# A change to a kernel

A Trainium2 kernel in raw Bass. Each change is traced through the code before it is run; then its result is given, and at the end why.

## The inputs

From the reference program:

~~~python
kernel_name = 'mk_macaron_d2_jaxref_r8_daa5a9'
~~~

The reference program's inputs, by name, type and shape:

~~~text
L0_attn_q: float32 [16, 256, 128]
L0_attn_w_qs: float32 [128, 1024]
L0_attn_w_ks: float32 [128, 1024]
L0_attn_w_vs: float32 [128, 1024]
L0_attn_w_rel_pos_k: float32 [192, 1024]
L0_attn_rel_embed_bias: float32 [1, 8, 1, 128]
L0_attn_rel_pos_bias: float32 [1, 8, 1, 128]
L0_attn_w_out: float32 [1024, 128]
L0_attn_b_out: float32 [128]
L0_ffn_wqkv: float32 [2, 128, 1536]
L0_ffn_q_scale: float32 [2, 64]
L0_ffn_k_scale: float32 [2, 64]
L0_ffn_wo: float32 [2, 512, 128]
L0_ffn_ln_g: float32 [2, 128]
L0_ffn_ln_b: float32 [2, 128]
L0_ffn_w1: float32 [2, 128, 682]
L0_ffn_b1: float32 [2, 682]
L0_ffn_w2: float32 [2, 341, 128]
L0_ffn_b2: float32 [2, 128]
L1_attn_in_w: float32 [128, 512]
L1_attn_in_b: float32 [512]
L1_attn_conv_w: float32 [4, 1, 256]
L1_attn_conv_b: float32 [256]
L1_attn_A: float32 [256, 16]
L1_attn_Dp: float32 [256]
L1_attn_B_w: float32 [256, 16]
L1_attn_B_b: float32 [16]
L1_attn_C_w: float32 [256, 16]
L1_attn_C_b: float32 [16]
L1_attn_dt_w: float32 [256, 256]
L1_attn_dt_b: float32 [256]
L1_attn_out_w: float32 [256, 128]
L1_attn_out_b: float32 [128]
L1_ffn_centroids: float32 [64, 128]
L1_ffn_expert_biases: float32 [64]
L1_ffn_Ws_up: float32 [128, 64]
L1_ffn_Ws_down: float32 [64, 128]
L1_ffn_W_up: float32 [64, 128, 64]
L1_ffn_W_down: float32 [64, 64, 128]
~~~

## The kernel

This version passes the check below. Parts that the changes do not touch are left out, as marked.

~~~python
import math
from contextlib import ExitStack
import numpy as np
import concourse.bass as bass
from concourse import mybir
F32 = mybir.dt.float32
BF16 = mybir.dt.bfloat16
ALU = mybir.AluOpType
ACT = mybir.ActivationFunctionType
AX = mybir.AxisListType.X
BATCH, SEQ, DIM = 16, 256, 128
GROUP_SEQS = 2
TOK = GROUP_SEQS * SEQ
TILES = TOK // 128
GROUPS = BATCH // GROUP_SEQS
DEPTH, LH, LD, WINDOW = 2, 8, 64, 64
INNER = LH * LD
HID = 341
HC = [(c * 128, min(128, HID - c * 128)) for c in range(3)]
AH, AD, REL = 8, 128, 192
EXPERTS, EF, TOP_K = 64, 64, 8
PAIRS = EXPERTS // 2
CH, STATES, CONV = 256, 16, 4
NEG = -3.0e38
class Signal:
    def __init__(self, sem):
        self.sem, self.n = sem, 0
# ... lines 28 to 34 left out
        self.engine = engine
# ... lines 36 to 44 left out
    b.ident = sb("ident", [128, 128])
    b.ident_bf = sb("ident_bf", [128, 128], BF16)
# ... lines 47 to 49 left out
    b.minus_half = sb("minus_half", [128, 1])
# ... lines 51 to 60 left out
    b.rows = sb("rows", [128, TILES, 128])
# ... lines 62 to 78 left out
    b.A = sb("A", [128, 2, STATES])
# ... lines 80 to 85 left out
    b.psum = ctx.enter_context(nc.psum_tensor("psum", [128, 8 * 512], F32))
# ... lines 87 to 89 left out
def bank(b, i, n=1):
    return b.psum[:, i * 512:(i + n) * 512]
def vec(b, name, n=128):
    at = b.vec_at[name]
# ... lines 94 to 96 left out
        self.b, self.at = b, 0
    def __call__(self, columns, dt=F32):
# ... lines 99 to 105 left out
    carve.at = WORK - STAGED
    return (carve(2 * 512).rearrange("p (c n) -> p c n", c=2), carve(2 * AH * AD).rearrange("p (c n) -> p c n", c=2),
            carve(DIM)[0:EXPERTS])
def weights(nc, b, A):
    with ExitStack() as ctx:
        sem = lambda name: ctx.enter_context(nc.semaphore(name))
        loaded, zeroed, products = sem("weights_loaded"), sem("rows_zeroed"), sem("setup_products")
# ... lines 113 to 125 left out
        row = lambda ap: ap.rearrange("(a p) -> a p", a=1)
# ... lines 127 to 138 left out
        for c, (at, n) in enumerate(HC):
# ... lines 140 to 240 left out
    def __init__(self, nc, b, sem, buffers=None):
# ... lines 242 to 245 left out
    def tensor(self, pe, src, banks, steps=(0, 1)):
        b = self.b
        if 0 in steps:
            self.nc.tensor.matmul(bank(b, banks[0]), b.centre_w[:], src, start=True, stop=True).then_inc(self.centred, 1)
        if 1 in steps:
            pe.wait_ge(self.squared, 1)
            self.nc.tensor.matmul(bank(b, banks[1]), b.mean_w[:], self.sq, start=True, stop=True).then_inc(self.variance, 1)
    def vector(self, dve, dst, banks, steps=(0, 1)):
        if 1 in steps:
            dve.wait_ge(self.inverse, 1)
            self.nc.vector.tensor_tensor(dst, self.rstd, bank(self.b, banks[0]), ALU.mult).then_inc(self.done, 1)
    def scalar(self, act, banks, steps=(0, 1)):
        b, s = self.b, self.nc.scalar
        if 0 in steps:
            act.wait_ge(self.centred, 1)
            s.activation(self.sq, bank(b, banks[0]), ACT.Square).then_inc(self.squared, 1)
        if 1 in steps:
            s.preload_act_table_set("natural_log_exp_and_others")
            act.wait_ge(self.variance, 1)
            s.activation(self.rstd, bank(b, banks[1]), ACT.Ln, bias=b.eps[:]).then_inc(self.logged, 1)
            act.wait_ge(self.logged, 1)
            s.activation(self.rstd, self.rstd, ACT.Exp, scale=-0.5).then_inc(self.inverse, 1)
# ... lines 268 to 273 left out
        def sem(name):
            self.held.append(self.ctx.enter_context(self.nc.semaphore(f"{prefix}_{name}", num=self.first + len(self.held))))
            return self.held[-1]
# ... lines 277 to 325 left out
        self.at = {"tensor": 0, "scalar": 0, "vector": 0, "gpsimd": 0, "sync": 0}
    def steps(self, part, n, upto):
        first = self.at[part]
        last = max(first, upto) if upto else first + n
        last = min(last, self.guest.STEPS) if self.guest else first
        self.at[part] = last
        return range(first, last)
    def tensor(self, pe, n=1, upto=None):
        for k in self.steps("tensor", n, upto):
            self.guest.tensor(pe, k)
    def scalar(self, act, n=1, upto=None):
        for k in self.steps("scalar", n, upto):
            self.guest.scalar(act, k)
    def vector(self, dve, n=1, upto=None):
        for k in self.steps("vector", n, upto):
            self.guest.vector(dve, k)
# ... lines 342 to 367 left out
class Experts:
    BESIDE = ((6,), 7)
    ALONE = ((5, 6, 0), 7)
    SLOTS = 4
    PRELUDE = 5
    STEPS = PRELUDE + PAIRS + 3
# ... lines 374 to 425 left out
    def scalar(self, act, k):
        nc, b = self.nc, self.b
        if k < 2:
            self.norm.scalar(act, self.norm_banks, steps=(k,))
        elif k == 2:
            act.wait_ge(self.chain, 1)
            nc.scalar.activation(self.prob[:], self.aff[:], ACT.Exp, scale=-1.0).then_inc(self.negated, 1)
        elif self.PRELUDE <= k <= self.PRELUDE + PAIRS:
            p = k - self.PRELUDE
            rows = 128 if p < PAIRS else EF
            if p == 0:
                act.wait_ge(self.stored, 16)
            act.wait_ge(self.up, p + 1)
            nc.scalar.activation(self.tanh_h[p % self.turns][0:rows], bank(b, self.ups[p % self.turns])[0:rows], ACT.Tanh, scale=0.5).then_inc(self.tanh, 1)
# ... lines 440 to 442 left out
        slot = p % self.SLOTS
# ... lines 444 to 508 left out
    beside = Beside(Experts(nc, b, sems.stage(f"{name}_experts"), carve, weight_rows, alone=not early) if late else None)
# ... lines 510 to 517 left out
    beside = Beside(StateSpace(nc, b, sems.stage("ssm"), carve, scratch[1], alone=not early) if late else None)
# ... lines 519 to 522 left out
class StateSpace:
# ... lines 524 to 526 left out
    C_SLOTS = 5
    STEPS = PRELUDE + SCANS + 2 + 2
# ... lines 529 to 532 left out
        self.dt_in, self.exped, self.plus_one, self.logged = (
            sem("dt_input_ready"), sem("softplus_exp"), sem("softplus_sum"), sem("softplus_log"))
# ... lines 535 to 538 left out
        self.spread_b, self.decay, self.driven, self.scanned, self.weighted, self.added = (
            sem("b_spread"), sem("decay_ready"), sem("drive_ready"), sem("scanned"), sem("weighted_ready"), sem("state_added"))
# ... lines 541 to 546 left out
        at = 2 * GROUP_SEQS * width
# ... lines 548 to 554 left out
        self.sums = (b.y[:], b.rows[:].rearrange("p t d -> p (t d)"))
# ... lines 556 to 634 left out
    def load_c(self, queue, n):
        slot = n % self.C_SLOTS
# ... lines 637 to 661 left out
    def vector(self, dve, k):
# ... lines 663 to 667 left out
        elif k == 3:
            steps = Chain(dve, self.conv_steps)
            for c in range(2):
                dve.wait_ge(self.z_ready, c + 1)
                dst = self.conv[:, c].rearrange("p (s n) -> p s n", s=GROUP_SEQS)
# ... lines 673 to 680 left out
        elif k == 4:
            bc, rest, high, mid, parts = self.bc, self.rest, self.high, self.mid, self.parts
            split = Chain(dve, self.split_steps)
# ... lines 684 to 707 left out
        elif 0 <= j <= self.SCANS + 1:
            if j == 0:
                dve.wait_ge(self.u_ready, 1)
            if 1 <= j <= self.SCANS:
# ... lines 712 to 717 left out
                for q in range(GROUP_SEQS):
                    at = slice(q * SEQ, (q + 1) * SEQ)
# ... lines 720 to 738 left out
def attn_stage(nc, b, sem, scratch, beside, space):
# ... lines 740 to 743 left out
    s_ready, summed, maxed, exped, inverted, normed = (sem("scores_ready"), sem("scores_summed"), sem("scores_maxed"), sem("scores_exped"),
# ... lines 745 to 747 left out
    carve.at = space
    v_sb = carve(TILES * AH * AD).rearrange("p (t n) -> p t n", t=TILES)
    two = lambda n: [carve(n) for _ in range(2)]
    q_e, q_p, k_t = two(TOK), carve(TOK), two(TOK)
    pos = carve(TILES * SEQ).rearrange("p (t k) -> p t k", t=TILES)
    probs = [t.rearrange("p (t k) -> p t k", t=TILES) for t in two(TILES * SEQ)]
# ... lines 754 to 756 left out
    neg_max, sums, inv = (carve(2 * TILES).rearrange("p (a t) -> p a t", a=2) for _ in range(3))
    half = AH * AD // 2
    DIST_BANKS, SCORE_BANKS, TURN_BANKS = (2, 0, 1, 2), (6, 7), (1, 0)
    ROUNDS = AH + 2
# ... lines 761 to 763 left out
    with nc.Block() as block:
        @block.tensor
        def _(pe):
# ... lines 767 to 782 left out
            def heads(h):
# ... lines 784 to 789 left out
            def project(h):
                pe.wait_ge(o_copied, h + 1)
                nc.tensor.matmul(bank(b, 3), b.w_out[:, h], o_t, start=h == 0, stop=h == AH - 1).then_inc(projected, 1)
# ... lines 793 to 800 left out
            def distances(h, tiles):
# ... lines 802 to 804 left out
                for t in tiles:
                    if t == 3:
                        pe.wait_ge(p_copied, TILES * h + 1)
                    first = 128 if t % 2 == 0 else 0
                    nc.tensor.matmul(bank(b, DIST_BANKS[t])[:, 0:384], q_p[:, t * 128:(t + 1) * 128],
                                     b.rel_k[:, h, first:first + 384], start=True, stop=True).then_inc(p_ready, 1)
            def scores(h):
                pe.wait_ge(k_copied, h + 1)
                for s in range(GROUP_SEQS):
                    for t in range(2):
                        at = (2 * s + t) * 128
                        ins = nc.tensor.matmul(bank(b, SCORE_BANKS[s])[:, t * SEQ:(t + 1) * SEQ], q_e[h % 2][:, at:at + 128],
                                               k_t[h % 2][:, s * SEQ:(s + 1) * SEQ], start=True, stop=True)
                    ins.then_inc(s_ready, 1)
# ... lines 819 to 852 left out
        def _(sp):
            for h in range(AH):
                slot = h % 2
# ... lines 856 to 867 left out
        def _(act):
# ... lines 869 to 878 left out
            def queries_keys(h):
# ... lines 880 to 882 left out
                if h >= 2:
                    act.wait_ge(s_ready, GROUP_SEQS * (h - 1))
                scale = AD ** -0.5
                nc.scalar.activation(q_p, bank(b, 6), ACT.Identity, bias=vec(b, ("rel_pos", h)), scale=scale)
                nc.scalar.activation(q_e[h % 2], bank(b, 6), ACT.Identity, bias=vec(b, ("rel_embed", h)), scale=scale).then_inc(q_biased, 1)
                act.wait_ge(k_ready, h + 1)
                nc.scalar.copy(k_t[h % 2], bank(b, 7)).then_inc(k_copied, 1)
# ... lines 890 to 895 left out
            def exps(h):
                for s in range(GROUP_SEQS):
                    act.wait_ge(maxed, GROUP_SEQS * h + s + 1)
                    for t in range(2 * s, 2 * s + 2):
                        ins = nc.scalar.activation(probs[h % 2][:, t, :], probs[h % 2][:, t, :], ACT.Exp, bias=neg_max[:, h % 2, t:t + 1],
                                                   accum_out=sums[:, h % 2, t:t + 1])
                    ins.then_inc(exped, 1)
            def normalise(h):
                act.wait_ge(inverted, h + 1)
                for s in range(GROUP_SEQS):
                    for t in range(2 * s, 2 * s + 2):
                        ins = nc.scalar.activation(probs[h % 2][:, t, :], probs[h % 2][:, t, :], ACT.Identity, scale=inv[:, h % 2, t:t + 1])
# ... lines 908 to 912 left out
            for i in range(ROUNDS):
                if 1 <= i <= AH:
                    exps(i - 1)
# ... lines 916 to 927 left out
        def _(dve):
# ... lines 929 to 933 left out
            for n in range(1, 2 * TILES, 2):
# ... lines 935 to 937 left out
                v.tensor_copy(v_sb[:, n // 2, half:], bank(b, n % 4)).then_inc(v_copied_v, 1)
            beside.vector(dve)
            def sums_and_maxima(h):
# ... lines 941 to 943 left out
                for s in range(GROUP_SEQS):
                    n = GROUP_SEQS * h + s
                    dve.wait_ge(s_ready, n + 1)
                    pair = probs[h % 2][:, 2 * s:2 * s + 2, :]
                    v.tensor_tensor(pair, bank(b, SCORE_BANKS[s]).rearrange("p (t k) -> p t k", t=2),
                                    pos[:, 2 * s:2 * s + 2, :], ALU.add).then_inc(summed, 1)
                    dve.wait_ge(summed, n + 1)
                    v.tensor_reduce(neg_max[:, h % 2, 2 * s:2 * s + 2], pair, AX, ALU.max, negate=True).then_inc(maxed, 1)
# ... lines 952 to 957 left out
            for i in range(ROUNDS):
# ... lines 959 to 964 left out
                if 1 <= i <= AH:
                    dve.wait_ge(exped, GROUP_SEQS * i)
                    v.reciprocal(inv[:, (i - 1) % 2], sums[:, (i - 1) % 2]).then_inc(inverted, 1)
# ... lines 968 to 974 left out
            v.scalar_tensor_tensor(out=b.x[:], in0=bank(b, 3), scalar=vec(b, ("b_out", 0)), in1=b.x[:], op0=ALU.add, op1=ALU.add)
def norm_block(nc, b, sem, src, dst, beside):
    norm = Norm(nc, b, sem)
    with nc.Block() as block:
# ... lines 979 to 989 left out
        def _(dve):
            norm.vector(dve, dst, (0, 1), steps=(0,))
            beside.vector(dve, upto=2)
            norm.vector(dve, dst, (0, 1), steps=(1,))
def ffn_stage(nc, b, stage_sem, beside, space, transfers):
    prefixed = lambda prefix: (lambda name: stage_sem(f"{prefix}_{name}"))
    norm_block(nc, b, prefixed("entry"), b.x[:], b.y[:], beside)
# ... lines 997 to 1013 stand in the diff
        self.o_copied_a, self.o_copied_v, self.mixed = sem("heads_copied_scalar"), sem("heads_copied_vector"), sem("mixed")
        self.y_ready, self.mixed_shifted, self.centred, self.h_squared = sem("y_ready"), sem("mixed_shifted"), sem("centred"), sem("hidden_squared")
        self.variance, self.logged, self.inverse, self.normed, self.affine = (
            sem("variance_ready"), sem("log_variance_ready"), sem("rstd_ready"), sem("normed"), sem("affine_done"))
        self.hidden, self.gelu, self.gated, self.out, self.y_done = sem("hidden_ready"), sem("gelu_ready"), sem("gated"), sem("down_ready"), sem("pass_done")
        carve = Carve(b)
        carve.at = space
        two = lambda n: [carve(n) for _ in range(2)]
# ... lines 1022 to 1039 stand in the diff
    def project_tensor(self, pe, i, k):
        nc, b = self.nc, self.b
        l, cols = self.where(i)
        if k == 0:
            pe.wait_ge(self.rows_shifted, i + 1)
        for n in (2 * k, 2 * k + 1):
            out = bank(b, 4 + n % 2)
            if 10 * i + n >= 2:
                pe.wait_ge(self.evicted, 10 * i + n - 1)
            if k < 3:
                t, part = n // 3, n % 3
                at = cols.start + t * 128
# ... lines 1052 to 1060 stand in the diff
                ins.then_inc(self.projected, 1)
    def project_scalar(self, act, i, k):
        s, b = self.nc.scalar, self.b
        raw, tile = self.raw, 2 * i
        for n in (2 * k, 2 * k + 1):
            src = bank(b, 4 + n % 2)
            act.wait_ge(self.projected, 10 * i + n + 1)
            if k < 3:
                t, part = n // 3, n % 3
                if part == 2:
# ... lines 1071 to 1093 stand in the diff
            v.tensor_tensor(c8, r8, table(2 * k, 0, LD), ALU.mult)
            v.tensor_tensor(s8[:, :, 0:32], r8[:, :, 32:64], table(2 * k + 1, 0, 32), ALU.mult)
# ... lines 1096 to 1139 stand in the diff
        if i >= 0:
# ... lines 1141 to 1214 stand in the diff
        dve.wait_ge(self.o_ready, self.GROUPS * i + (2, 6)[t])
        v.reciprocal(sums, sums).then_inc(self.inverted, 1)
        dve.wait_ge(self.inverted, tile + 1)
        if i >= 1:
# ... lines 1219 to 1237 stand in the diff
        one, two = (bank(b, n) for n in self.mix_banks(i))
        if k == 0:
# ... lines 1240 to 1246 stand in the diff
                    ins = nc.tensor.transpose((one, two)[t][:, j * 128:(j + 1) * 128], self.heads[:, t, j * 128:(j + 1) * 128], b.ident[:])
                ins.then_inc(self.o_turned, 1)
        elif k == 1:
            pe.wait_ge(self.o_copied_a, i + 1)
# ... lines 1251 to 1254 left out
        elif k == 2:
            pe.wait_ge(self.mixed_shifted, i + 1)
            nc.tensor.matmul(two[:, 0:SEQ], b.centre_w[:], b.xn[:, cols], start=True, stop=True).then_inc(self.centred, 1)
# ... lines 1258 to 1260 left out
        elif k <= 5:
            pe.wait_ge(self.affine, i + 1)
            for c in ((0, 1), (2,))[k - 4]:
                at, rows = HC[c]
                if c == 2:
                    pe.wait_ge(self.gated, 3 * i + 1)
                for side, first in enumerate((at + HID, at)):
                    ins = nc.tensor.matmul((one, two)[c % 2][0:rows, side * SEQ:(side + 1) * SEQ], b.w1[:, l, first:first + rows], b.sq[:, cols],
                                           start=True, stop=True)
                ins.then_inc(self.hidden, 1)
        else:
            pe.wait_ge(self.gated, 3 * i + 2)
            for c in range(3):
                rows = HC[c][1]
                if c == 2:
                    pe.wait_ge(self.gated, 3 * i + 3)
                ins = nc.tensor.matmul(two[:, 0:SEQ], b.w2[0:rows, l, c], self.k_t[i % 2][0:rows, c], start=c == 0, stop=c == 2)
            ins.then_inc(self.out, 1)
    def mix_scalar(self, act, i, k):
        s, b = self.nc.scalar, self.b
        l, cols = self.where(i)
        one, two = (bank(b, n) for n in self.mix_banks(i))
        if k == 0:
            act.wait_ge(self.o_turned, 2 * i + 1)
            s.copy(self.o_t[:, :, 0:128], one.rearrange("p (j n) -> p j n", j=4)).then_inc(self.o_copied_a, 1)
        elif k == 2:
            act.wait_ge(self.centred, i + 1)
            s.activation(b.sq[:, cols], two[:, 0:SEQ], ACT.Square).then_inc(self.h_squared, 1)
        elif k == 3:
            s.preload_act_table_set("natural_log_exp_and_others")
            act.wait_ge(self.variance, i + 1)
            s.activation(b.rstd[:, cols], one[:, 0:SEQ], ACT.Ln, bias=b.eps[:]).then_inc(self.logged, 1)
            act.wait_ge(self.logged, i + 1)
            s.activation(b.rstd[:, cols], b.rstd[:, cols], ACT.Exp, scale=-0.5).then_inc(self.inverse, 1)
        elif k in (4, 5):
            for c in ((0, 1), (2,))[k - 4]:
                rows = HC[c][1]
                act.wait_ge(self.hidden, 3 * i + c + 1)
                s.activation(self.q_t[i % 2][0:rows, c], (one, two)[c % 2][0:rows, 0:SEQ], ACT.Gelu,
                             bias=vec(b, (("b1_gate", c), l), rows)).then_inc(self.gelu, 1)
    def shift(self, dve, cols):
        b, v = self.b, self.nc.vector
        first, last = cols.start, cols.stop
        v.tensor_copy(b.xn[0:64, cols], b.y[0:64, cols])
        v.memset(b.xn[64:128, first:first + 1], 0.0)
        return v.tensor_copy(b.xn[64:128, first + 1:last], b.y[64:128, first:last - 1])
    def mix_vector(self, dve, i, k):
        v, b = self.nc.vector, self.b
        l, cols = self.where(i)
        one, two = (bank(b, n) for n in self.mix_banks(i))
        y = b.y[:, cols]
        if k == 0:
            dve.wait_ge(self.o_turned, 2 * i + 2)
            v.tensor_copy(self.o_t[:, :, 128:256], two.rearrange("p (j n) -> p j n", j=4)).then_inc(self.o_copied_v, 1)
        elif k == 1:
            dve.wait_ge(self.mixed, i + 1)
            v.tensor_tensor(y, y, one[:, 0:SEQ], ALU.add).then_inc(self.y_ready, 1)
            dve.wait_ge(self.y_ready, i + 1)
            self.shift(dve, cols).then_inc(self.mixed_shifted, 1)
        elif k == 3:
            dve.wait_ge(self.inverse, i + 1)
            v.tensor_tensor(b.xn[:, cols], b.rstd[:, cols], two[:, 0:SEQ], ALU.mult).then_inc(self.normed, 1)
            dve.wait_ge(self.normed, i + 1)
            v.tensor_scalar(b.sq[:, cols], b.xn[:, cols], vec(b, ("ln_g", l)), vec(b, ("ln_b", l)), ALU.mult, ALU.add).then_inc(self.affine, 1)
        elif k in (4, 5):
            for c in ((0, 1), (2,))[k - 4]:
                rows = HC[c][1]
                dve.wait_ge(self.gelu, 3 * i + c + 1)
                v.scalar_tensor_tensor(out=self.k_t[i % 2][0:rows, c], in0=(one, two)[c % 2][0:rows, SEQ:2 * SEQ], scalar=vec(b, (("b1_value", c), l), rows),
                                       in1=self.q_t[i % 2][0:rows, c], op0=ALU.add, op1=ALU.mult).then_inc(self.gated, 1)
        elif k == 6:
            dve.wait_ge(self.out, i + 1)
            v.scalar_tensor_tensor(out=y, in0=two[:, 0:SEQ], scalar=vec(b, ("b2", l)), in1=y, op0=ALU.add, op1=ALU.add).then_inc(self.y_done, 1)
            dve.wait_ge(self.y_done, i + 1)
            if l < DEPTH - 1:
# ... lines 1336 to 1417 stand in the diff
            @block.vector
# ... lines 1419 to 1457 stand in the diff
                    sp.dma_start(dst, src).then_inc(transfers[1], 16)
                beside.sync(sp)
def hand_over(nc, b, sem):
# ... lines 1461 to 1465 left out
def build_program(nc, A, out):
    with ExitStack() as ctx:
# ... lines 1468 to 1471 left out
        dst = out.rearrange("b n d -> (b n) d")
        sems = Semaphores(nc)
        def stages(g, early, late):
            load = lambda beside: load_tokens(nc, b, sems.stage("load"), src, g, beside)
            first_and_third(nc, b, sems, "first", A["weight_rows"], early, late, load if early else None,
# ... lines 1477 to 1481 left out
            if late:
                store_tokens(nc, b, sems.stage("store"), dst, g - 1, early)
# ... lines 1484 to 1487 left out
        with nc.Fori(1, GROUPS) as g:
            stages(g, True, True)
        stages(GROUPS, False, True)
def constants():
# ... lines 1492 to 1495 left out
    wide = p[:, None] + 64 - np.arange(192)[None, :]
    mask = np.concatenate([np.where((d >= 0) & (d <= WINDOW), 0.0, NEG) for d in (near, wide)], axis=1).astype(f)
    half = np.arange(0, LD, 2, dtype=f)
    inv_freq = (f(1.0) / f(10000.0) ** (half / f(LD))).astype(f)
    t = np.arange(SEQ, dtype=f)
    freqs = np.concatenate([t[:, None] * inv_freq[None, :]] * 2, axis=1).astype(f)
    base = ((half + f(0.4 * LD)) / f(1.4 * LD)).astype(f)
    power = ((t - SEQ // 2) / f(WINDOW // 2)).astype(f)
    scale = np.concatenate([base[None, :] ** power[:, None]] * 2, axis=1).astype(f)
    sign = np.where(np.arange(LD) < LD // 2, -1.0, 1.0).astype(f)
    cos, sin = np.cos(freqs), np.sin(freqs) * sign
    rope = np.stack([cos * scale * 8, sin * scale * 8, cos / scale, sin / scale]).astype(f)
    rope = rope.reshape(4, 2, 128, LD).transpose(2, 0, 1, 3)
# ... lines 1509 to 1520 left out
    probs = np.where(absd > 0, np.exp((conc - 1.0) * log_d - rate * absd - log_norm), 0.0) + 1e-8
    feat_gamma = probs / probs.max(axis=-1, keepdims=True)
# ... lines 1523 to 1526 left out
    return {"const_ident": np.eye(128, dtype=f), "const_fold32": fold32, "const_mask": mask,
# ... lines 1528 to 1532 left out
    arrays, A = {}, {}
# ... lines 1534 to 1536 left out
        A[name] = nc.dram_tensor(f"in_{name}", a.shape, mybir.dt.from_np(a.dtype), kind="ExternalInput").ap()
# ... lines 1538 to 1544 left out
~~~

## The check

Each version is built for the chip and then run in the instruction-level simulator with its race detector on. The run must end, and the outputs must be finite and agree with the reference within bounds. A version can fail by a data race, a semaphore race, a deadlock, NaN or inf, wrong values, a read of memory that it has not written, or a refusal by the build. The simulator fills memory that was never written with NaN and refuses most reads of bytes that still belong to an earlier tile.

## Change 1, to the kernel above

~~~diff
--- before.py
+++ after.py
@@ -997,17 +997,13 @@
     LocalFfn(nc, b, prefixed("passes"), space).run(beside, transfers)
 class LocalFfn:
     PASSES = DEPTH * GROUP_SEQS
-    PROJECT, ATTEND, MIX = 5, 8, 7
     GROUPS = 6
-    SLOT_HEADS = (0, 2, 1, 3)
-    UNIT_OF = (0, 1, 2, 2, 3, 3)
-    LAST_OF = (0, 1, 3, 5)
     def __init__(self, nc, b, sem, space):
         self.nc, self.b = nc, b
         self.rows_shifted, self.projected, self.evicted = sem("rows_shifted"), sem("projected"), sem("projections_evicted")
         self.squared, self.summed, self.clipped, self.inv_norm = sem("qk_squared"), sem("squares_summed"), sem("sums_clipped"), sem("inverse_norms")
-        self.split, self.k_split, self.added, self.k_added, self.rotated = (
-            sem("query_parts_ready"), sem("key_parts_ready"), sem("query_parts_added"), sem("key_parts_added"), sem("rotated"))
+        self.split, self.k_split, self.added, self.k_added, self.q_rotated, self.k_rotated = (
+            sem("query_parts_ready"), sem("key_parts_ready"), sem("query_parts_added"), sem("key_parts_added"), sem("queries_rotated"), sem("keys_rotated"))
         self.zeroed, self.s_ready, self.maxed, self.exped = sem("weights_zeroed"), sem("scores_ready"), sem("scores_maxed"), sem("scores_exped")
         self.p_turned, self.p_copied_a, self.p_copied_v = sem("probs_turned"), sem("probs_copied_scalar"), sem("probs_copied_vector")
         self.o_ready, self.inverted, self.scaled, self.o_turned = sem("heads_ready"), sem("sums_inverted"), sem("heads_scaled"), sem("heads_turned")
@@ -1022,18 +1018,14 @@
         self.q_t, self.k_t = ([t.rearrange("p (j n) -> p j n", j=4) for t in two(4 * SEQ)] for _ in range(2))
         self.v_sb = [t.rearrange("p (t n) -> p t n", t=2) for t in two(2 * INNER)]
         self.raw, self.cosine, self.sine = two(2 * INNER), two(2 * INNER), two(2 * INNER)
-        self.probs = [t.rearrange("p (h k) -> p h k", h=4) for t in two(4 * SEQ)]
+        self.probs_near, self.probs_wide = two(512), two(512)
         self.probs_t = two(512)
         self.heads = carve(2 * INNER).rearrange("p (t n) -> p t n", t=2)
         self.o_t = carve(4 * SEQ).rearrange("p (j n) -> p j n", j=4)
         self.lens, self.neg_max, self.sums = two(16), two(16), two(16)
-        self.scores = bank(b, 0, 2).rearrange("p (h k) -> p h k", h=4)
     @staticmethod
     def where(i):
         return i // GROUP_SEQS, slice(i % GROUP_SEQS * SEQ, (i % GROUP_SEQS + 1) * SEQ)
-    @staticmethod
-    def columns(t):
-        return (128, 256) if t == 0 else (64, 256)
     @staticmethod
     def mix_banks(i):
         return (4, 5) if i % 2 == 0 else (0, 1)
@@ -1052,9 +1044,8 @@
                 nc.tensor.matmul(out, b.xn[:, at:at + 128], b.wqkv[:, l, part * INNER:(part + 1) * INNER],
                                  start=True, stop=True).then_inc(self.projected, 1)
             else:
-                t, part = k - 3, n % 2
-                if part == 0:
-                    pe.wait_ge(self.rotated, 2 * i + t + 1)
+                t, part = k - 3, 1 - n % 2
+                pe.wait_ge((self.q_rotated, self.k_rotated)[part], 2 * i + t + 1)
                 for j in range(4):
                     at = part * INNER + j * 128
                     ins = nc.tensor.transpose(out[:, j * 128:(j + 1) * 128], self.cosine[t][:, at:at + 128], b.ident[:])
@@ -1071,23 +1062,26 @@
                     s.copy(self.v_sb[i % 2][:, t], src).then_inc(self.evicted, 1)
                 else:
                     if part == 0 and i >= 1:
-                        act.wait_ge(self.rotated, tile - 1 + t)
+                        act.wait_ge(self.q_rotated, tile - 1 + t)
+                        act.wait_ge(self.k_rotated, tile - 1 + t)
                     s.copy(raw[t][:, part * INNER:(part + 1) * INNER], src).then_inc(self.evicted, 1)
                 if part == 1:
                     act.wait_ge(self.evicted, 10 * i + n + 1)
                     s.activation(self.sine[t], raw[t], ACT.Square).then_inc(self.squared, 1)
             else:
-                dst = (self.q_t, self.k_t)[n % 2][i % 2]
+                dst = (self.k_t, self.q_t)[n % 2][i % 2]
                 s.copy(dst[:, :, (k - 3) * 128:(k - 2) * 128], src.rearrange("p (j n) -> p j n", j=4)).then_inc(self.evicted, 1)
     def project_vector(self, dve, i, t):
         v, b = self.nc.vector, self.b
         l, tile = i // GROUP_SEQS, 2 * i + t
         dve.wait_ge(self.squared, tile + 1)
         if i >= 1:
-            dve.wait_ge(self.rotated, tile - 1)
+            dve.wait_ge(self.q_rotated, tile - 1)
             dve.wait_ge(self.projected, 10 * (i - 1) + 8 + 2 * t)
-        v.tensor_reduce(self.lens[t], self.sine[t].rearrange("p (h d) -> p h d", d=LD), AX, ALU.add).then_inc(self.summed, 1)
+        lens = self.lens[t]
+        v.tensor_reduce(lens, self.sine[t].rearrange("p (h d) -> p h d", d=LD), AX, ALU.add).then_inc(self.summed, 1)
         dve.wait_ge(self.summed, tile + 1)
+        v.tensor_scalar(lens, lens, 1e-24, None, ALU.max).then_inc(self.clipped, 1)
         for k in (1, 0):
             r8, c8, s8 = (x[t][:, k * INNER:(k + 1) * INNER].rearrange("p (h d) -> p h d", d=LD) for x in (self.raw, self.cosine, self.sine))
             table = lambda n, x0, x1: b.rope_w[:, l, n, t, x0:x1].unsqueeze(1).broadcast_to([128, LH, x1 - x0])
@@ -1096,44 +1090,49 @@
             ins = v.tensor_tensor(s8[:, :, 32:64], r8[:, :, 0:32], table(2 * k + 1, 32, 64), ALU.mult)
             ins.then_inc(self.split if k == 0 else self.k_split, 1)
         dve.wait_ge(self.k_split, tile + 1)
-        keys = slice(INNER, 2 * INNER)
-        v.tensor_tensor(self.cosine[t][:, keys], self.cosine[t][:, keys], self.sine[t][:, keys], ALU.add).then_inc(self.k_added, 1)
+        keys = self.cosine[t][:, INNER:2 * INNER]
+        v.tensor_tensor(keys, keys, self.sine[t][:, INNER:2 * INNER], ALU.add).then_inc(self.k_added, 1)
+        dve.wait_ge(self.k_added, tile + 1)
+        dve.wait_ge(self.inv_norm, 2 * tile + 1)
+        keys = keys.rearrange("p (h d) -> p h d", d=LD)
+        v.tensor_tensor(keys, keys, lens[:, LH:].unsqueeze(2).broadcast_to([128, LH, LD]), ALU.mult).then_inc(self.k_rotated, 1)
     def project_gpsimd(self, pool, i, t):
         b, tile = self.b, 2 * i + t
-        lens, cosine, sine = self.lens[t], self.cosine[t], self.sine[t]
-        pool.wait_ge(self.summed, tile + 1)
-        pool.tensor_scalar(lens, lens, 1e-24, None, ALU.max).then_inc(self.clipped, 1)
+        lens, queries, sine = self.lens[t], self.cosine[t][:, 0:INNER], self.sine[t]
         pool.wait_ge(self.clipped, tile + 1)
-        pool.tensor_tensor(lens, lens, b.minus_half[:].broadcast_to([128, 16]), ALU.pow).then_inc(self.inv_norm, 1)
+        for half in (lens[:, LH:], lens[:, 0:LH]):
+            pool.tensor_tensor(half, half, b.minus_half[:].broadcast_to([128, LH]), ALU.pow).then_inc(self.inv_norm, 1)
         pool.wait_ge(self.split, tile + 1)
-        pool.tensor_tensor(cosine[:, 0:INNER], cosine[:, 0:INNER], sine[:, 0:INNER], ALU.add).then_inc(self.added, 1)
+        pool.tensor_tensor(queries, queries, sine[:, 0:INNER], ALU.add).then_inc(self.added, 1)
         pool.wait_ge(self.added, tile + 1)
-        pool.wait_ge(self.k_added, tile + 1)
-        pool.wait_ge(self.inv_norm, tile + 1)
-        both = cosine.rearrange("p (h d) -> p h d", d=LD)
-        pool.tensor_tensor(both, both, lens.unsqueeze(2).broadcast_to([128, 16, LD]), ALU.mult).then_inc(self.rotated, 1)
-    def unit_scores(self, pe, i, u):
+        pool.wait_ge(self.inv_norm, 2 * tile + 2)
+        queries = queries.rearrange("p (h d) -> p h d", d=LD)
+        pool.tensor_tensor(queries, queries, lens[:, 0:LH].unsqueeze(2).broadcast_to([128, LH, LD]), ALU.mult).then_inc(self.q_rotated, 1)
+    def group_scores(self, pe, i, m):
         nc, b = self.nc, self.b
-        t, half = u // 2, u % 2
-        first, last = self.columns(t)
-        n = last - first
-        keys = 0 if t == 0 else first
-        if u == 0:
+        t, heads, n = self.group(m)
+        keys = SEQ - n if t else 0
+        if m == 0:
             pe.wait_ge(self.evicted, 10 * (i + 1))
             if i == 2:
                 pe.wait_ge(self.y_done, 2)
-        if 4 * i + u >= 1:
-            pe.wait_ge(self.exped, 4 * i + u)
+        if 6 * i + m >= 2:
+            pe.wait_ge(self.exped, 6 * i + m - 1)
+        out = self.scores(m)
         mask = b.mask_bf[:, 0:128] if t == 0 else b.mask_bf[:, 128:320]
-        for k in range(2):
-            nc.tensor.matmul(self.scores[:, 2 * k:2 * k + 2, first:last], b.ident_bf[:],
-                             mask.unsqueeze(1).broadcast_to([128, 2, n]), start=True, stop=False)
-        for x in (0, 2, 1, 3):
-            head = 4 * half + self.SLOT_HEADS[x]
+        nc.tensor.matmul(out, b.ident_bf[:], mask.unsqueeze(1).broadcast_to([128, len(heads), n]), start=True, stop=False)
+        for x, head in enumerate(heads):
             rows = slice(64 * (head % 2), 64 * (head % 2) + 64)
-            ins = nc.tensor.matmul(self.scores[:, x, first:last], self.q_t[i % 2][rows, head // 2, t * 128:(t + 1) * 128],
-                                   self.k_t[i % 2][rows, head // 2, keys:keys + n], start=False, stop=x % 2 == 1)
+            ins = nc.tensor.matmul(out[:, x], self.q_t[i % 2][rows, head // 2, t * 128:(t + 1) * 128],
+                                   self.k_t[i % 2][rows, head // 2, keys:keys + n], start=False, stop=x == len(heads) - 1)
         ins.then_inc(self.s_ready, 1)
+    def group(self, m):
+        return (0, range(4 * m, 4 * m + 4), 128) if m < 2 else (1, range(2 * m - 4, 2 * m - 2), 192)
+    def scores(self, m):
+        _, heads, n = self.group(m)
+        return bank(self.b, m % 2)[:, 0:len(heads) * n].rearrange("p (h k) -> p h k", k=n)
+    def probs_of(self, m):
+        return self.probs_near[m % 2] if m < 2 else self.probs_wide[m % 2]
     def group_copied(self, queue, i, m):
         if m < 0:
             i, m = i - 1, self.GROUPS - 1
@@ -1141,74 +1140,71 @@
             queue.wait_ge(self.p_copied_v if m % 2 else self.p_copied_a, 3 * i + m // 2 + 1)
     def turn_probs(self, pe, i, m):
         nc, b = self.nc, self.b
-        u = self.UNIT_OF[m]
-        pe.wait_ge(self.exped, 4 * i + u + 1)
+        pe.wait_ge(self.exped, 6 * i + m + 1)
         self.group_copied(pe, i, m - 1)
+        flat = self.probs_of(m)
         for n in range(4):
-            x, c = (n, 1) if u < 2 else (2 * (m % 2) + n // 2, n % 2)
-            ins = nc.tensor.transpose(bank(b, 2)[:, n * 128:(n + 1) * 128], self.probs[u % 2][:, x, c * 128:(c + 1) * 128], b.ident[:])
+            ins = nc.tensor.transpose(bank(b, 2)[:, n * 128:(n + 1) * 128], flat[:, n * 128:(n + 1) * 128], b.ident[:])
         ins.then_inc(self.p_turned, 1)
     def values(self, pe, i, m):
         nc, b = self.nc, self.b
-        u = self.UNIT_OF[m]
-        t, half = u // 2, u % 2
+        t, heads, _ = self.group(m)
         self.group_copied(pe, i, m)
         if m in (0, 2) and 2 * i + t >= 1:
             pe.wait_ge(self.scaled, 2 * i + t)
         for n in range(4):
-            x, c, chunks = (n, 0, 1) if u < 2 else (2 * (m % 2) + n // 2, n % 2, 2)
-            head = 4 * half + self.SLOT_HEADS[x]
+            head, c = heads[n // (1 + t)], n % (1 + t)
             ins = nc.tensor.matmul(bank(b, 3)[:, head * LD:(head + 1) * LD], self.probs_t[m % 2][:, n * 128:(n + 1) * 128],
-                                   self.v_sb[i % 2][:, c, head * LD:(head + 1) * LD], start=c == 0, stop=c == chunks - 1)
+                                   self.v_sb[i % 2][:, c, head * LD:(head + 1) * LD], start=c == 0, stop=c == t)
         ins.then_inc(self.o_ready, 1)
-    def attend_tensor(self, pe, i, k):
-        if k == 0:
-            self.unit_scores(pe, i, 0)
-        elif k <= self.GROUPS:
-            m = k - 1
-            self.turn_probs(pe, i, m)
-            u = self.UNIT_OF[m]
-            if m in (0, 1, 2):
-                self.unit_scores(pe, i, u + 1)
-            if m >= 1:
+    def attend_tensor(self, pe, i, r):
+        if r == 0:
+            self.group_scores(pe, i, 0)
+            self.group_scores(pe, i, 1)
+        else:
+            m = r - 1
+            if m < self.GROUPS:
+                self.turn_probs(pe, i, m)
+            if m + 2 < self.GROUPS:
+                self.group_scores(pe, i, m + 2)
+            if 1 <= m <= self.GROUPS:
                 self.values(pe, i, m - 1)
-        else:
-            self.values(pe, i, self.GROUPS - 1)
     def copy_probs(self, queue, copy, i, m, copied):
         group = self.GROUPS * i + m
         queue.wait_ge(self.p_turned, group + 1)
         if group >= 2:
             queue.wait_ge(self.o_ready, group - 1)
         copy(self.probs_t[m % 2], bank(self.b, 2)).then_inc(copied, 1)
-    def exps(self, act, i, u):
-        t, half, unit = u // 2, u % 2, 4 * i + u
-        first, last = self.columns(t)
-        act.wait_ge(self.maxed, unit + 1)
-        if unit >= 2:
-            act.wait_ge(self.p_turned, self.GROUPS * ((unit - 2) // 4) + self.LAST_OF[(unit - 2) % 4] + 1)
-        for x in range(4):
-            at = 8 * t + 4 * half
-            head = at + self.SLOT_HEADS[x]
-            ins = self.nc.scalar.activation(self.probs[u % 2][:, x, first:last], self.scores[:, x, first:last], ACT.Exp,
-                                            bias=self.neg_max[i % 2][:, at + x:at + x + 1], accum_out=self.sums[i % 2][:, head:head + 1])
+    def exps(self, act, i, m):
+        t, heads, n = self.group(m)
+        group = self.GROUPS * i + m
+        act.wait_ge(self.maxed, group + 1)
+        if t and m >= 4:
+            act.wait_ge(self.p_turned, group - 1)
+        elif i >= 1:
+            act.wait_ge(self.p_turned, group - (3 if t else 5))
+        out = self.probs_of(m).rearrange("p (h k) -> p h k", h=len(heads))
+        for x, head in enumerate(heads):
+            at = 8 * t + head
+            ins = self.nc.scalar.activation(out[:, x, -n:] if t else out[:, x], self.scores(m)[:, x], ACT.Exp,
+                                            bias=self.neg_max[i % 2][:, at:at + 1], accum_out=self.sums[i % 2][:, at:at + 1])
         ins.then_inc(self.exped, 1)
-    def attend_scalar(self, act, i, k):
-        if k == 0:
+    def attend_scalar(self, act, i, r):
+        if r == 0:
             if i == 0:
                 act.wait_ge(self.zeroed, 1)
             self.exps(act, i, 0)
-        elif k <= self.GROUPS:
-            m = k - 1
+        elif r <= self.GROUPS:
+            m = r - 1
+            if m + 1 < self.GROUPS:
+                self.exps(act, i, m + 1)
             if m % 2 == 0:
                 self.copy_probs(act, self.nc.scalar.copy, i, m, self.p_copied_a)
-            if m in (0, 1, 2):
-                self.exps(act, i, self.UNIT_OF[m] + 1)
-    def maxima(self, dve, i, u):
-        t, half, unit = u // 2, u % 2, 4 * i + u
-        first, last = self.columns(t)
-        dve.wait_ge(self.s_ready, unit + 1)
-        at = 8 * t + 4 * half
-        self.nc.vector.tensor_reduce(self.neg_max[i % 2][:, at:at + 4], self.scores[:, :, first:last], AX, ALU.max, negate=True).then_inc(self.maxed, 1)
+    def maxima(self, dve, i, m):
+        t, heads, n = self.group(m)
+        at = 8 * t + heads[0]
+        dve.wait_ge(self.s_ready, self.GROUPS * i + m + 1)
+        self.nc.vector.tensor_reduce(self.neg_max[i % 2][:, at:at + len(heads)], self.scores(m), AX, ALU.max, negate=True).then_inc(self.maxed, 1)
     def scale_heads(self, dve, i, t):
         v, tile = self.nc.vector, 2 * i + t
         sums = self.sums[i % 2][:, 8 * t:8 * t + 8]
@@ -1219,19 +1215,20 @@
             dve.wait_ge(self.o_turned, tile - 1)
         v.tensor_tensor(self.heads[:, t].rearrange("p (h d) -> p h d", d=LD), bank(self.b, 3).rearrange("p (h d) -> p h d", d=LD),
                         sums.unsqueeze(2).broadcast_to([128, LH, LD]), ALU.mult).then_inc(self.scaled, 1)
-    def attend_vector(self, dve, i, k):
-        if k == 0:
+    def attend_vector(self, dve, i, r):
+        if r == 0:
             self.maxima(dve, i, 0)
-        elif k <= self.GROUPS:
-            m = k - 1
-            if m in (0, 1, 2):
-                self.maxima(dve, i, self.UNIT_OF[m] + 1)
-            if m % 2 == 1:
+            self.maxima(dve, i, 1)
+        else:
+            m = r - 1
+            if m % 2 == 1 and m < self.GROUPS:
                 self.copy_probs(dve, self.nc.vector.tensor_copy, i, m, self.p_copied_v)
+            if m + 2 < self.GROUPS:
+                self.maxima(dve, i, m + 2)
             if m == 2:
                 self.scale_heads(dve, i, 0)
-        else:
-            self.scale_heads(dve, i, 1)
+            if m == self.GROUPS:
+                self.scale_heads(dve, i, 1)
     def mix_tensor(self, pe, i, k):
         nc, b = self.nc, self.b
         l, cols = self.where(i)
@@ -1240,7 +1237,7 @@
             if i % 2 == 0:
                 pe.wait_ge(self.evicted, 10 * (i + 2))
             else:
-                pe.wait_ge(self.exped, 4 * (i + 1))
+                pe.wait_ge(self.exped, self.GROUPS * (i + 1))
             for t in range(2):
                 pe.wait_ge(self.scaled, 2 * i + t + 1)
                 for j in range(4):
@@ -1336,82 +1333,82 @@
                 self.shift(dve, cols).then_inc(self.rows_shifted, 1)
             else:
                 v.scalar_tensor_tensor(out=b.x[:, cols], in0=y, scalar=0.5, in1=b.x[:, cols], op0=ALU.mult, op1=ALU.add)
+    ROUNDS = 8
+    PROJECT_AT = {0: 0, 1: 1, 2: 2, 5: 3, 7: 4}
+    TILE_AT = {1: 0, 3: 1}
+    MIX_AT = {0: 0, 1: 1, 2: 2, 3: 3, 4: 4, 5: 5, 6: 6}
+    @staticmethod
+    def due(guests, r):
+        return (r + 1) * guests // LocalFfn.ROUNDS - r * guests // LocalFfn.ROUNDS
     def run(self, beside, transfers):
-        P, A, M = self.PROJECT, self.ATTEND, self.MIX
-        due = lambda guests, k, n: (k + 1) * guests // n - k * guests // n
+        due, R = self.due, range(self.ROUNDS)
+        def project(queue, step, i, r, at):
+            if r in at:
+                step(queue, i, at[r])
         with self.nc.Block() as block:
             @block.tensor
             def _(pe):
-                for k in range(P):
+                for k in range(5):
                     self.project_tensor(pe, 0, k)
-                    if k >= 2:
-                        beside.tensor(pe)
-                for k in range(A):
-                    self.attend_tensor(pe, 0, k)
-                    if k < P:
-                        self.project_tensor(pe, 1, k)
-                    beside.tensor(pe, due(5, k, A))
-                for k in range(A):
-                    self.attend_tensor(pe, 1, k)
-                    if k < M:
-                        self.mix_tensor(pe, 0, k)
-                    beside.tensor(pe, due(5, k, A))
-                for k in range(M):
-                    if k < P:
-                        self.project_tensor(pe, 2, k)
-                    self.mix_tensor(pe, 1, k)
-                    beside.tensor(pe, due(7, k, M))
-                for k in range(A):
-                    self.attend_tensor(pe, 2, k)
-                    if k < P:
-                        self.project_tensor(pe, 3, k)
-                    beside.tensor(pe, due(5, k, A))
-                for k in range(A):
-                    self.attend_tensor(pe, 3, k)
-                    if k < M:
-                        self.mix_tensor(pe, 2, k)
-                    beside.tensor(pe, due(5, k, A))
-                for k in range(M):
-                    self.mix_tensor(pe, 3, k)
-                    beside.tensor(pe, due(8, k, M))
+                    if k == 2:
+                        beside.tensor(pe, 2)
+                for r in R:
+                    self.attend_tensor(pe, 0, r)
+                    project(pe, self.project_tensor, 1, r, self.PROJECT_AT)
+                    beside.tensor(pe, due(5, r))
+                for r in R:
+                    self.attend_tensor(pe, 1, r)
+                    project(pe, self.mix_tensor, 0, r, self.MIX_AT)
+                    beside.tensor(pe, due(6, r))
+                for r in R:
+                    project(pe, self.project_tensor, 2, r, self.PROJECT_AT)
+                    project(pe, self.mix_tensor, 1, r, self.MIX_AT)
+                    beside.tensor(pe, due(7, r))
+                for r in R:
+                    self.attend_tensor(pe, 2, r)
+                    project(pe, self.project_tensor, 3, r, self.PROJECT_AT)
+                    beside.tensor(pe, due(5, r))
+                for r in R:
+                    self.attend_tensor(pe, 3, r)
+                    project(pe, self.mix_tensor, 2, r, self.MIX_AT)
+                    beside.tensor(pe, due(6, r))
+                for r in R:
+                    project(pe, self.mix_tensor, 3, r, self.MIX_AT)
+                    beside.tensor(pe, due(7, r))
             @block.scalar
             def _(act):
-                for k in range(P):
+                for k in range(5):
                     self.project_scalar(act, 0, k)
-                    if k >= 2:
-                        beside.scalar(act)
-                for k in range(A):
-                    self.attend_scalar(act, 0, k)
-                    if k < P:
-                        self.project_scalar(act, 1, k)
-                    beside.scalar(act, due(5, k, A))
-                for k in range(A):
-                    self.attend_scalar(act, 1, k)
-                    if k < M:
-                        self.mix_scalar(act, 0, k)
-                    beside.scalar(act, due(5, k, A))
-                for k in range(M):
-                    if k < P:
-                        self.project_scalar(act, 2, k)
-                    self.mix_scalar(act, 1, k)
-                    beside.scalar(act, due(7, k, M))
-                for k in range(A):
-                    self.attend_scalar(act, 2, k)
-                    if k < P:
-                        self.project_scalar(act, 3, k)
-                    beside.scalar(act, due(5, k, A))
-                for k in range(A):
-                    self.attend_scalar(act, 3, k)
-                    if k < M:
-                        self.mix_scalar(act, 2, k)
-                    beside.scalar(act, due(5, k, A))
-                for k in range(M):
-                    self.mix_scalar(act, 3, k)
-                    beside.scalar(act, due(8, k, M))
+                    if k == 2:
+                        beside.scalar(act, 2)
+                for r in R:
+                    self.attend_scalar(act, 0, r)
+                    project(act, self.project_scalar, 1, r, self.PROJECT_AT)
+                    beside.scalar(act, due(5, r))
+                for r in R:
+                    self.attend_scalar(act, 1, r)
+                    project(act, self.mix_scalar, 0, r, self.MIX_AT)
+                    beside.scalar(act, due(6, r))
+                for r in R:
+                    project(act, self.project_scalar, 2, r, self.PROJECT_AT)
+                    project(act, self.mix_scalar, 1, r, self.MIX_AT)
+                    beside.scalar(act, due(7, r))
+                for r in R:
+                    self.attend_scalar(act, 2, r)
+                    project(act, self.project_scalar, 3, r, self.PROJECT_AT)
+                    beside.scalar(act, due(5, r))
+                for r in R:
+                    self.attend_scalar(act, 3, r)
+                    project(act, self.mix_scalar, 2, r, self.MIX_AT)
+                    beside.scalar(act, due(6, r))
+                for r in R:
+                    project(act, self.mix_scalar, 3, r, self.MIX_AT)
+                    beside.scalar(act, due(7, r))
             @block.gpsimd
             def _(pool):
-                pool.memset(self.probs[0][:, :, 0:64], 0.0)
-                pool.memset(self.probs[1][:, :, 0:64], 0.0).then_inc(self.zeroed, 1)
+                for wide in self.probs_wide:
+                    ins = pool.memset(wide.rearrange("p (h k) -> p h k", h=2)[:, :, 0:64], 0.0)
+                ins.then_inc(self.zeroed, 1)
                 for i in range(self.PASSES):
                     for t in range(2):
                         self.project_gpsimd(pool, i, t)
@@ -1419,39 +1416,32 @@
             def _(dve):
                 for i in range(GROUP_SEQS):
                     self.shift(dve, self.where(i)[1]).then_inc(self.rows_shifted, 1)
-                for k in range(P):
-                    if k in (1, 3):
-                        self.project_vector(dve, 0, k // 2)
-                    if k >= 2:
-                        beside.vector(dve)
-                for k in range(A):
-                    self.attend_vector(dve, 0, k)
-                    if k in (1, 3):
-                        self.project_vector(dve, 1, k // 2)
-                    beside.vector(dve, due(5, k, A))
-                for k in range(A):
-                    self.attend_vector(dve, 1, k)
-                    if k < M:
-                        self.mix_vector(dve, 0, k)
-                    beside.vector(dve, due(5, k, A))
-                for k in range(M):
-                    if k in (1, 3):
-                        self.project_vector(dve, 2, k // 2)
-                    self.mix_vector(dve, 1, k)
-                    beside.vector(dve, due(7, k, M))
-                for k in range(A):
-                    self.attend_vector(dve, 2, k)
-                    if k in (1, 3):
-                        self.project_vector(dve, 3, k // 2)
-                    beside.vector(dve, due(5, k, A))
-                for k in range(A):
-                    self.attend_vector(dve, 3, k)
-                    if k < M:
-                        self.mix_vector(dve, 2, k)
-                    beside.vector(dve, due(5, k, A))
-                for k in range(M):
-                    self.mix_vector(dve, 3, k)
-                    beside.vector(dve, due(8, k, M))
+                for t in range(2):
+                    self.project_vector(dve, 0, t)
+                beside.vector(dve, 2)
+                for r in R:
+                    self.attend_vector(dve, 0, r)
+                    project(dve, self.project_vector, 1, r, self.TILE_AT)
+                    beside.vector(dve, due(5, r))
+                for r in R:
+                    self.attend_vector(dve, 1, r)
+                    project(dve, self.mix_vector, 0, r, self.MIX_AT)
+                    beside.vector(dve, due(6, r))
+                for r in R:
+                    project(dve, self.project_vector, 2, r, self.TILE_AT)
+                    project(dve, self.mix_vector, 1, r, self.MIX_AT)
+                    beside.vector(dve, due(7, r))
+                for r in R:
+                    self.attend_vector(dve, 2, r)
+                    project(dve, self.project_vector, 3, r, self.TILE_AT)
+                    beside.vector(dve, due(5, r))
+                for r in R:
+                    self.attend_vector(dve, 3, r)
+                    project(dve, self.mix_vector, 2, r, self.MIX_AT)
+                    beside.vector(dve, due(6, r))
+                for r in R:
+                    project(dve, self.mix_vector, 3, r, self.MIX_AT)
+                    beside.vector(dve, due(7, r))
             @block.sync
             def _(sp):
                 for dst, src in transfers[0]:
~~~

### Trace

1. Hunks in order.
- Constants `PROJECT`, `SLOT_HEADS`, `UNIT_OF`, `LAST_OF` removed; `rotated` split into `q_rotated`, `k_rotated`.
- `probs` becomes `probs_near`, `probs_wide` (2×512 each); `self.scores` removed.
- `project_tensor`, `project_scalar`: keys transposed first (`part = 1 - n % 2`), new waits, destinations swapped.
- `project_vector`: gains the clip of `lens` and the key scaling; waits `inv_norm`.
- `project_gpsimd`: two `pow` halves, query scaling only.
- `group_scores`, `scores`: six groups a pass, bank `m % 2`, heads in natural order.
- `turn_probs`, `values`, `exps`, `maxima`, `attend_*`: counts go from 4 to 6 a pass.
- `mix_tensor`: `exped` at `6 * (i + 1)`.
- `run`: eight rounds, new guest counts, memsets of `probs_wide`.

2. Space and semaphores. The probabilities took 2×1024 columns and now take 4×512: no growth. One semaphore is added; where the numbering starts is in lines left out.

3. Score shapes. For m<2 the output is 4 heads × 128 = 512 fp32, a full bank. For m≥2 it is 2 × 192 = 384, with `keys = 256 - 192 = 64`, as `first` was. `group(2..5)` gives heads 0-1, 2-3, 4-5, 6-7. The mask matmul with `start=True` covers exactly the columns the head matmuls add to, so accumulation is sound.

4. Which matmuls share a bank? `rows = slice(64 * (head % 2), 64 * (head % 2) + 64)`: even heads contract over partitions 0-63, odd heads over 64-127. The Trainium skill, "TensorE: Matmul & The Clock Gate", says the row tile follows the start partition of the operands, and that matmuls in distinct row groups run concurrently.
- Old code: slots x=0,1 lay in bank 0, x=2,3 in bank 1. `SLOT_HEADS = (0, 2, 1, 3)` put heads 0,2 in bank 0 and heads 1,3 in bank 1. The order `(0, 2, 1, 3)` alternated banks, and each bank received heads of one row tile only.
- New code, i=0, m=0: head 0 (rows 0-63) writes bank 0 columns 0:128, head 1 (rows 64-127) writes bank 0 columns 128:256, then heads 2 and 3 do the same at 256:384 and 384:512. All write 128 output partitions, so all four quadrants are shared.
- m=2: head 0 writes bank 0 columns 0:192, head 1 writes 192:384. m=5: heads 6, 7 in bank 1.
- Is anything between them? The loop `for x, head in enumerate(heads)` holds no wait; the only increment is `ins.then_inc(self.s_ready, 1)` on the last.
- The Trainium skill, "PSUM — Partial Sum Buffer", says different row tiles cannot access one bank at once, that software must synchronise them, and that such writes raise a collision; disjoint columns do not help. In-order start and completion of matmuls does not keep the two streams from overlapping.
Finding: a PSUM bank conflict in every group, first at i=0, m=0.

5. The `lens` chain, tile 0. DVE: reduce, wait `summed` 1, clip, `clipped` 1. Pool waits `clipped` 1, raises `lens[:, LH:]` (`inv_norm` 1), then `lens[:, 0:LH]` (2). DVE waits `2 * tile + 1` = 1 and reads only the key half; Pool waits 2 for its half. Tile 7 uses 15 and 16. The next increments need `clipped` of the next tile, which DVE issues after its wait. Reuse at tile 2: the reduce overwrites `lens[0]`; Pool's read is closed by `q_rotated` ≥ 1. DVE's own earlier read is closed through `squared`, since ACT waited `k_rotated` ≥ `tile - 1 + t` before refilling `raw`.

6. Reuse of `cosine[t]`. For pass i-1, k=3+t, the transposes are n=6+2t (keys) and 7+2t (queries), giving `projected` up to `10 * (i - 1) + 8 + 2 * t`: the wait covers both. ACT's n even goes to `k_t`, matching `part = 1`. Consistent.

7. Score banks. `group_scores` waits `exped ≥ 6i+m-1`, the exps of group g-2, the last reader of that bank; those exps waited `maxed`, so DVE's read is finished too. At i=1, m=0 this is 5, group 4 in bank 0. DVE on group g+1 and ACT on group g use different banks. At i=2, banks 0 and 1 come from mix pass 1, closed by `y_done` ≥ 2. Mix pass 1 waits `exped` 12, all of pass 1.

8. Probability buffers. m=4 overwrites `probs_wide[0]`, last read by turn 2, count 6i+3 = `group - 1`. m=0, i=1: last read by turn 0 of pass 0, count 1 = 6-5; m=1: 2 = 7-5. m=2, i=1: turn 4, count 5 = 8-3; m=3: 6 = 9-3. All exact. `out[:, x, -192:]` is columns 64:256, and 0:64 stay zero. Each core runs the two memsets in order, so `zeroed` on the second covers both; PE's read follows through `exped`.

9. `values`. t=0: `heads[n]`, c=0. t=1: head `heads[n // 2]`, chunk `n % 2`, matching the flat layout head × 256. Each head's group closes before the next `start`. Bank 3 is guarded by `scaled`: m=2 waits 2i+1; `scale_heads(0)` waits `o_ready` 6i+2, issued by PE in r=3, a round before values(2).

10. Deadlock? Round r≥1, m=r-1. PE: turn(m) needs exps(m), from ACT's round r-1, and the copy of m-1, also from round r-1. scores(m+2) needs exps(m). ACT: exps(m+1) needs maxima(m+1), DVE round r-1; for m+1=4 it needs turn 2, already issued. DVE at r=1 runs `project_vector` tile 0, needing `squared` from ACT at k=0,1 (n=1); ACT's `q_rotated` and `k_rotated` waits there refer to the previous pass. Tile 1 needs n=4, k=2 at r=2, and runs at r=3. DVE's new wait on `inv_norm` depends on Pool, which depends only on DVE's earlier `clipped` and `split`. Mix pass 0 waits `evicted` 20, finished in the previous phase. No cycle appears.

11. Guest steps. Old: 3+5+5+7+5+5+8 = 38. New: 2+5+6+7+5+6+7 = 38, on all three engines, at the same rounds. The prologue on DVE places its two steps after both tiles; PE and ACT issue theirs after k=2, before PE waits for rotation at k=3. Step j on PE may wait on DVE's earlier step: with the norm block ending at `upto=2`, steps 2 and 3 run here. The guest's tensor and vector lines are left out. If PE blocked on DVE's step 2, DVE would still arrive, since both tiles need only projections n≤4, already issued. ACT's squares also precede its guest steps.

12. Weighing. Counts, buffer reuse, shapes and values close. The one open fault is step 4: the removal of `SLOT_HEADS` puts matmuls of row tiles 0 and 64 back to back into one bank with no wait, on every schedule, from the first group. The forecast is a PSUM bank conflict reported as a race; a refusal at build is the lesser alternative, and the printed lines show no such check.

Verdict before the run: it fails with a data race (chance of passing: 17 in 100).

### Result

The version failed with a data race.

~~~text
PsumBankConflict: PSUM bank conflict (core 0): PE WRITE(psum) and the earlier PE WRITE(psum) both use PSUM bank 0, partitions 0-31, and nothing orders them: the earlier instruction is PE instruction #31 and engine PE is only synchronized with PE instructions through #29. PSUM collision: two Tensor Engine matmuls from different row tiles (stationary operands at SBUF partitions 0 and 64, tiling mode 64x128) write the same PSUM bank quadrant (partitions 0-127 and 0-127) without ordering. The PE array runs different row tiles of one tiling mode concurrently; on trn2 this is NRT error 1004 (PSUM_COLLISION) at 4 or more fp32 columns per matmul and silently wrong sums at 1-2 columns.
Prior Instruction I-259 :  PE Matmult out=[dt.float32@psum_set:[[4096, 128], [1, 128]]] in=[dt.float32@work_set+2048:[[21920, 64], [1, 128]], dt.float32@work_set:[[21920, 64], [1, 128]]] start_tensor_calc=False stop_tensor_calc=False tile_size=(64, 128) tile_position=(0, 0) 
Current Instruction I-260 :  PE Matmult out=[dt.float32@psum_set+128:[[4096, 128], [1, 128]]] in=[dt.float32@work_set+1404928:[[21920, 64], [1, 128]], dt.float32@work_set+1402880:[[21920, 64], [1, 128]]] start_tensor_calc=False stop_tensor_calc=False tile_size=(64, 128) tile_position=(64, 0) 
~~~

## Trying a fix

Step 4 found this fault. I-259 and I-260 are heads 0 and 1 of group 0: stationary partitions 0 and 64, adjacent 128-column outputs in bank 0. A repair must give each bank one row tile; grouping heads by parity does so without splitting a group, for `m < 2` and `m >= 2` alike.

~~~diff
--- before.py
+++ after.py
@@ -1128,5 +1128,8 @@
         ins.then_inc(self.s_ready, 1)
     def group(self, m):
-        return (0, range(4 * m, 4 * m + 4), 128) if m < 2 else (1, range(2 * m - 4, 2 * m - 2), 192)
+        first = 4 * (m // 2 - 1) + m % 2
+        return (0, range(m, LH, 2), 128) if m < 2 else (1, range(first, first + 4, 2), 192)
+    def slot(self, m):
+        return 4 * m if m < 2 else 2 * m + 4
     def scores(self, m):
         _, heads, n = self.group(m)
@@ -1188,5 +1191,5 @@
             at = 8 * t + head
             ins = self.nc.scalar.activation(out[:, x, -n:] if t else out[:, x], self.scores(m)[:, x], ACT.Exp,
-                                            bias=self.neg_max[i % 2][:, at:at + 1], accum_out=self.sums[i % 2][:, at:at + 1])
+                                            bias=self.neg_max[i % 2][:, self.slot(m) + x:self.slot(m) + x + 1], accum_out=self.sums[i % 2][:, at:at + 1])
         ins.then_inc(self.exped, 1)
     def attend_scalar(self, act, i, r):
@@ -1203,5 +1206,5 @@
     def maxima(self, dve, i, m):
         t, heads, n = self.group(m)
-        at = 8 * t + heads[0]
+        at = self.slot(m)
         dve.wait_ge(self.s_ready, self.GROUPS * i + m + 1)
         self.nc.vector.tensor_reduce(self.neg_max[i % 2][:, at:at + len(heads)], self.scores(m), AX, ALU.max, negate=True).then_inc(self.maxed, 1)
~~~

Even heads now use partitions 0-63 and only bank 0, odd heads partitions 64-127 and only bank 1. The groups are 0,2,4,6; 1,3,5,7; 0,2; 1,3; 4,6; 5,7. `neg_max` is packed by group into slots 0-15, while `sums` and `values` still index by head, and no count changes. A mistake in the head index of `sums` or `values` would give wrong values. The larger risk is a fault hidden behind the early stop, in the new rounds or the guest order, whose lines are partly left out. Chance of passing: 84 in 100.

The patched version passed the check.

The run confirms one row tile per bank as a cure: the score matmuls reach the banks in another grouping, with no wait added. It gives up the consecutive order of heads within a group and the indexing of `neg_max` by head. The statement before the run that a repair must give each bank one row tile is too strict: a semaphore wait between matmuls of different row tiles would also order their writes. No other printed place needs mending. The hidden fault that the forecast feared did not show. The packing of `neg_max` passed together with the grouping and was not tested alone; the patched version was not run on a chip.

## Why change 1 failed

The rule that decides the case comes from the Trainium skill, "PSUM — Partial Sum Buffer": different row tiles must not access one bank at once, and software has to order them. In the passing kernel `SLOT_HEADS = (0, 2, 1, 3)` kept even heads in bank 0 and odd heads in bank 1, under the same `rows` slice.

A chip would be harmed too: the skill page reports error 1004 from 4 fp32 columns per matmul, and these write 128 or 192 (not run on a chip).

The trace in hindsight. Step 4 decided it and holds. One detail of step 10 is off and changes nothing: it places n=1 at "k=0,1", but `for n in (2 * k, 2 * k + 1)` puts n=1 in k=0 alone. Step 1 is also loose where it names `values` among the places whose counts go from 4 to 6 a pass: `p_turned` and `o_ready` already counted six, and only `s_ready`, `maxed` and `exped` changed. That changes nothing either.

Step 12's alternative, a refusal at build, is settled: the fault was reported in the run. Step 2 (semaphore numbering) and step 11 (guest tensor and vector code) rested on left-out lines and said so. The patched version differs from the failing one only in head grouping and the indexing of `neg_max`, so the added semaphore, the 38 guest steps and the waits of steps 5 to 10 built and ran in the simulator.

To carry over. When a change regroups matmuls that use different row tiles of the array, such as those at partitions 0 and 64 here, list for each PSUM bank and 32-partition quadrant the row tile and tiling mode of every matmul that writes it, and look for two different row tiles of one tiling mode with no wait or explicit drain between them. A removed permutation such as `SLOT_HEADS` may be what kept one row tile per bank.
